# A change to a kernel

A Trainium2 kernel in raw Bass. Each change is traced through the code before it is run; then its result is given, and at the end why.

## The inputs

The reference program's inputs, by name, type and shape:

~~~text
dense_ctx: float32 [512, 16]
ids: int32 [512, 39]
tbl_0: float32 [1000, 16]
tbl_1: float32 [1250, 16]
tbl_2: float32 [1250, 16]
tbl_3: float32 [1250, 16]
tbl_4: float32 [12500, 16]
tbl_5: float32 [12500, 16]
tbl_6: float32 [125000, 16]
tbl_7: float32 [1000, 16]
tbl_8: float32 [1000, 16]
tbl_9: float32 [12500, 16]
tbl_10: float32 [125000, 16]
tbl_11: float32 [1000, 16]
tbl_12: float32 [1250, 16]
tbl_13: float32 [12500, 16]
tbl_14: float32 [1000, 16]
tbl_15: float32 [12500, 16]
tbl_16: float32 [1000, 16]
tbl_17: float32 [12500, 16]
tbl_18: float32 [12500, 16]
tbl_19: float32 [1000, 16]
tbl_20: float32 [125000, 16]
tbl_21: float32 [1000, 16]
tbl_22: float32 [12500, 16]
tbl_23: float32 [125000, 16]
tbl_24: float32 [1000, 16]
tbl_25: float32 [125000, 16]
tbl_26: float32 [12500, 16]
tbl_27: float32 [125000, 16]
tbl_28: float32 [125000, 16]
tbl_29: float32 [1250, 16]
tbl_30: float32 [125000, 16]
tbl_31: float32 [1000, 16]
tbl_32: float32 [1000, 16]
tbl_33: float32 [1000, 16]
tbl_34: float32 [12500, 16]
tbl_35: float32 [12500, 16]
tbl_36: float32 [125000, 16]
tbl_37: float32 [125000, 16]
tbl_38: float32 [12500, 16]
W_top1: float32 [400, 512]
b_top1: float32 [512]
W_top2: float32 [512, 256]
b_top2: float32 [256]
W_top3: float32 [256, 1]
L0_rec_f0: float32 [1521, 128]
L0_rec_f1: float32 [4992, 128]
L0_rec_f2: float32 [4992, 128]
~~~

## The kernel

This version passes the check below. Parts that the changes do not touch are left out, as marked.

~~~python
from contextlib import ExitStack
import concourse.bass as bass
import numpy as np
from concourse import mybir
F32 = mybir.dt.float32
F32R = mybir.dt.float32r
BF16 = mybir.dt.bfloat16
I32 = mybir.dt.int32
ALU = mybir.AluOpType
ACT = mybir.ActivationFunctionType
AX_X = mybir.AxisListType.X
P = 128
BATCH = 512
FIELDS = 39
D = 16
MAPS = 128
PARTS = 3
PF = PARTS * FIELDS
GROUPS = BATCH // P
CB = 32
CHUNKS = BATCH // CB
PER_GROUP = P // CB
N = CB * D
SHIFTS = (FIELDS + 1) // 2
PER_TILE = 3
T0 = -(-SHIFTS // PER_TILE)
FI, GJ = 10, 4
LONE, PAIR, WHOLE = 0, (1, 2), 3
CUTS = len(PAIR) + 1
AHEAD = 2
FQ, GQ = P // 32, P // GJ
SB = 8
SUBS = CB // SB
FG = FIELDS + 1
H1, H2 = 512, 256
HALF = BATCH // 2
FIRST_GATHERS = 12
ITEMS0 = T0 + 1 + AHEAD
ITEMS = T0 + 1 + FI
SMALL_ROWS = 8 * P
SMALL_TABLES = 8
def fold(rows):
    parts = max(n for n in range(1, P + 1) if rows % n == 0)
    return parts, rows // parts
def runs(fields):
    found = []
    for n, f in enumerate(fields):
        if found and found[-1][1] + found[-1][2] == f:
            found[-1] = (*found[-1][:2], found[-1][2] + 1)
        else:
            found.append((n, f, 1))
    return found
def tile_rows(t):
    return FIELDS * min(PER_TILE, SHIFTS - PER_TILE * t)
def build_program(nc, a):
# ... lines 56 to 61 left out
    x1_dram = nc.dram_tensor("x1_dram", [CHUNKS, MAPS, N], F32, kind="Internal").ap()
    with ExitStack() as ctx:
        def sb(name, shape, dt=F32):
            return ctx.enter_context(nc.sbuf_tensor(name, shape, dt))
        def bank(name, shape, dt=F32):
            return ctx.enter_context(nc.psum_tensor(name, shape, dt))
        def sem(name):
            return ctx.enter_context(nc.semaphore(name))
# ... lines 70 to 73 left out
        ident = sb("ident", [P, P])
        mask = sb("mask", [P, SB])
        row_numbers = {k: sb(f"row_numbers_{k}_sb", [P, k]) for k in sorted({k for _, k in folds})}
        w0 = sb("w0", [PER_TILE * FIELDS, T0, MAPS])
        w1_hi = sb("w1_hi", [P, FI, CUTS, MAPS], F32R)
        w1_lo = sb("w1_lo", [P, FI, CUTS, MAPS], F32R)
        w1_whole = sb("w1_whole", [P, FI, MAPS])
        w2 = sb("w2", [P, FIELDS, MAPS])
        ids = sb("ids_sb", [P, GROUPS, FIELDS], I32)
        ids_now = sb("ids_now", [P, FIELDS], I32)
        emb = sb("emb", [P, FIELDS, D])
        emb_parts = sb("emb_parts", [P, D, PF], BF16)
        x0_parts = sb("x0_parts", [PF, CHUNKS * SUBS, D, SB], BF16)
        x0_thrice = sb("x0_thrice", [PER_TILE * FIELDS, N])
        z0 = sb("z0", [PER_TILE * FIELDS, 2, N])
        x1 = sb("x1", [MAPS, N])
        x1_pat = sb("x1_pat", [P, 2, GJ, N])
        z1 = sb("z1", [P, 2, GJ - 1, N])
        z1_hi = sb("z1_hi", [P, 2, CUTS, N], F32R)
        z1_lo = sb("z1_lo", [P, 2, CUTS, N], F32R)
        x2 = sb("x2", [MAPS, SUBS, D * SB])
        x2_t = sb("x2_t", [P, SUBS, MAPS])
        x0_diag = sb("x0_diag", [P, SUBS, SB, FG])
        g_sum = sb("g_sum", [MAPS, FG, HALF + CB])
        out0 = sb("out0", [MAPS, BATCH])
        out1 = sb("out1", [MAPS, BATCH])
        out2 = sb("out2", [MAPS, BATCH])
        dense = sb("dense_sb", [P, GROUPS, D])
        bias1 = sb("bias1", [P, H1 // P])
        bias2 = sb("bias2", [P, H2 // P])
        wt3 = sb("wt3", [P, H2 // P])
        wt1 = x1_pat[:, 0, 0:3, :]
        wt1_dense = x1_pat[0:D, 0, 3, :]
        wt2 = x1_pat[:, 1, 0:2, :].rearrange("p a (k n) -> p (a k) n", k=2)
        z1_flat = z1[:, :, :, :].rearrange("p a j n -> p (a j) n")
        h1 = z1_flat[:, 0:H1 // P, :]
        h2 = z1_flat[:, H1 // P:H1 // P + H2 // P, :]
        dense_t = x1[0:D, :]
        y = x2[0:1, :, :].rearrange("o s n -> o (s n)")
        g_flat = g_sum[:, :, :].rearrange("g f b -> g (f b)")
        w1_raw = g_flat[:, 0:FI * GJ * MAPS].rearrange("p (f j m) -> p f j m", f=FI, j=GJ)
        w0_mirror = g_flat[0:PER_TILE * FIELDS, FI * GJ * MAPS:FI * GJ * MAPS + T0 * MAPS].rearrange(
            "p (t m) -> p t m", t=T0)
        x1_choice = x2[:, :, :].rearrange("p j (o q) -> p j o q", o=FQ)
# ... lines 118 to 121 left out
        pat = bank("pat", [P, 2, N])
        acc1 = bank("acc1", [MAPS, N])
        acc0 = bank("acc0", [MAPS, N])
        z1_lone = bank("z1_lone", [P, 2, N])
        misc = bank("misc", [P, 2, N])
        turned = misc[:, 0, :]
        sums = misc[:, 1, 0:SB * FG]
        tail_sums = [sums, z1_lone[:, 1, 0:SB * FG]]
        x0_t = turned[:, 0:SUBS * FIELDS].rearrange("p (s f) -> p s f", s=SUBS)
        x2t_ps = turned.rearrange("p (s m) -> p s m", s=SUBS)
        parts_t = misc[:, :, :].bitcast(BF16).rearrange("p a (d b) -> p (a d) b", b=P)
        h1_bank = [pat[:, 0, :], pat[:, 1, :], acc0[:], z1_lone[:, 0, :]]
        h2_bank = [misc[:, 0, :], misc[:, 1, :]]
        ids_bank = [pat[:, n // 4, P * (n % 4):P * (n % 4) + P] for n in range(len(small))]
        small_halves = [small[:len(small) // 2], small[len(small) // 2:]]
        chosen_half = [acc0, misc[:, 1, :]]
        def chosen(n, count=1):
            h = int(n >= len(small_halves[0]))
            n -= h * len(small_halves[0])
            return chosen_half[h][:, D * n:D * (n + count)]
        x1_first_bank = [acc1[:], misc[:, 0, :], misc[:, 1, :], z1_lone[:, 1, :]]
        y_bank = z1_lone[0:1, 1, :]
        consts_in = sem("consts_in")
# ... lines 145 to 177 left out
        l0_step = sem("l0_step")
        x1_ready = sem("x1_ready")
        choice_ready = sem("choice_ready")
        x1_first_made = sem("x1_first_made")
# ... lines 182 to 200 left out
        g_ready = sem("g_ready")
        g_kept = sem("g_kept")
        out2_done = sem("out2_done")
        out2_ready = sem("out2_ready")
        out1_ready = sem("out1_ready")
        h1_done = sem("h1_done")
        h1_ready = sem("h1_ready")
        h2_done = sem("h2_done")
        h2_ready = sem("h2_ready")
        y_done = sem("y_done")
        y_ready = sem("y_ready")
        y_out = sem("y_out")
        def at_least(eng, s, value):
            if not isinstance(value, int) or value > 0:
                eng.wait_ge(s, value)
        def is_first(c):
            return isinstance(c, int) and c == 0
        def over_chunks(eng, body, halfway):
            body(0, False, 1, 0, None)
            body(1, False, 1, 0, None)
            with eng.Fori(0, GROUPS - 2) as t:
                body(t * PER_GROUP + 2, False, t + 1, 0, t + 1)
                with eng.Fori(1, PER_GROUP) as q:
                    body(t * PER_GROUP + q + 2, False, t + 2, 0, None)
            halfway()
            body(CHUNKS - PER_GROUP - 2, False, GROUPS - 1, -HALF, GROUPS - 1)
            with eng.Fori(CHUNKS - PER_GROUP - 1, CHUNKS - 2) as c:
                body(c, False, GROUPS, -HALF, None)
            body(CHUNKS - 2, False, GROUPS, -HALF, None)
            body(CHUNKS - 1, True, GROUPS, -HALF, None)
        def shifts(i):
            return [0] if i == 0 else [t for t in (2 * i - 1, 2 * i) if t < T0]
        def order(last):
            fields = [("field", i + AHEAD) for i in range(FI - AHEAD if last else FI)]
            if last:
                return fields
            found = []
            for i, field in enumerate(fields):
                found.append(field)
                if i == 0:
                    found.append(("thrice", 0))
                found += [("shift", t) for t in shifts(i)]
            return found
        def pattern_ready(eng, c, last, what):
            n = order(last).index(what)
            at_least(eng, pat_ready, c * ITEMS + ITEMS0 + n + 1)
            return n % 2
        block = ctx.enter_context(nc.Block())
        @block.sync
        def _(sp):
# ... lines 251 to 261 left out
            for fq in range(FQ):
                fields = min(FI, FIELDS - FI * fq)
                sp.dma_start(w1_raw[32 * fq:32 * fq + 32, 0:fields, :, :].rearrange("p f j m -> p f (j m)"),
                             w1_rows[FI * fq:FI * fq + fields, :, :].rearrange("f q n -> q f n")).then_inc(w1_in, 16)
            sp.dma_start(w2[:], w2_rows).then_inc(w2_in, 16)
            with nc.allow_non_contiguous_dma(reason="a few hundred words"):
                sp.dma_start(bias1[:], a["b_top1"].rearrange("(k p) -> p k", p=P)).then_inc(small_in, 16)
                sp.dma_start(bias2[:], a["b_top2"].rearrange("(k p) -> p k", p=P)).then_inc(small_in, 16)
                sp.dma_start(wt3[:], a["W_top3"].rearrange("(k p) o -> p (k o)", p=P)).then_inc(small_in, 16)
            def spread(c):
                at_least(sp, x1_ready, c + 1)
                sp.dma_start(x1_dram[c], x1[:]).then_inc(x1_stored, 16)
                at_least(sp, x1_stored, 16 * c)
                if not (isinstance(c, int) and c == 1):
                    at_least(sp, z1_ready, FI * c - FI)
                for fq in range(FQ):
                    sp.dma_start(x1_pat[32 * fq:32 * fq + 32, c % 2, :, :].rearrange("q j n -> q (j n)"),
                                 x1_dram[c].rearrange("(q j) n -> q (j n)", j=GJ)).then_inc(x1_pat_in, 16)
            spread(1)
            with sp.Fori(2, CHUNKS) as c:
                spread(c)
            sp.wait_ge(z1_ready, FI * (CHUNKS - 1))
            sp.dma_start(wt1, a["W_top1"][0:3 * MAPS, :].rearrange("(k p) n -> p k n", p=P)).then_inc(wt1_in, 16)
            sp.dma_start(wt1_dense, a["W_top1"][3 * MAPS:3 * MAPS + D, :]).then_inc(wt1_in, 16)
            sp.wait_ge(z1_ready, FI * CHUNKS)
            sp.dma_start(wt2, a["W_top2"].rearrange("(k p) n -> p k n", p=P)).then_inc(wt2_in, 16)
            sp.wait_ge(y_ready, 1)
# ... lines 289 to 291 left out
        def _(pool):
            def stage_ids(t):
                if not is_first(t):
                    pool.wait_ge(gathered, t * (16 * FIELDS) - 16 * len(small))
                pool.tensor_copy(ids_now[:], ids[:, bass.ds(t, 1), :].rearrange("p o f -> p (o f)")).then_inc(ids_staged, 1)
                at_least(pool, ids_staged, t + 1)
                at_least(pool, split_step, t * 4)
            def gather(fields):
                for f in fields:
                    pool.indirect_dma_start(
                        out=emb[:, f, :], out_offset=None, in_=a[f"tbl_{f}"][:, :],
                        in_offset=bass.IndirectOffsetOnAxis(ap=ids_now[:, f:f + 1], axis=0),
                    ).then_inc(gathered, 16)
            def cut_pair(c, i):
                at_least(pool, pair_hi_ready, c * FI + i + 1)
                if not (is_first(c) and i < 2):
                    at_least(pool, pair_step, c * FI + (i - 1))
                pool.tensor_tensor(z1_lo[:, i % 2, 1:3, :], z1[:, i % 2, 0:2, :],
                                   z1_hi[:, i % 2, 1:3, :].bitcast(F32), ALU.subtract).then_inc(pair_lo_ready, 1)
            def body(c, last, fields):
                for i in range(FI):
                    if i + AHEAD < FI:
                        cut_pair(c, i + AHEAD)
                    elif not last:
                        cut_pair(c + 1, i + AHEAD - FI)
                    share = (2, 3, 3, 3, 0, 0, 1, 0, 1, 1)[i]
                    gather(fields[:share])
                    fields = fields[share:]
            def part_of(fields, q, n):
                size = -(-len(fields) // n)
                return fields[size * q:size * q + size]
# ... lines 323 to 344 left out
        def _(dve):
            def cut_embeddings(t, k):
                value = emb[:, :, :].rearrange("p f d -> p d f")
                part = [emb_parts[:, :, FIELDS * j:FIELDS * j + FIELDS] for j in range(PARTS)]
                if k == 0:
                    at_least(dve, gathered, t * (16 * FIELDS) + 16 * len(large))
                    at_least(dve, parts_turned, t)
                    dve.tensor_copy(part[0], value).then_inc(split_step, 1)
                elif k == 1:
                    at_least(dve, split_step, t * 4 + 1)
                    dve.tensor_tensor(value, value, part[0], ALU.subtract).then_inc(split_step, 1)
                elif k == 2:
                    at_least(dve, split_step, t * 4 + 2)
                    dve.tensor_copy(part[1], value).then_inc(split_step, 1)
                else:
                    at_least(dve, split_step, t * 4 + 3)
                    dve.tensor_tensor(part[2], value, part[1], ALU.subtract).then_inc(split_step, 1)
# ... lines 362 to 375 left out
            dve.tensor_copy(x0_diag[:, :, :, FIELDS], mask[:].rearrange("p (o b) -> p o b", o=1)
                            .to_broadcast([P, SUBS, SB])).then_inc(mask_set, 1)
            for j in range(GJ):
                dve.tensor_copy(x1_choice[:, j, :, :], ident[:].rearrange("p (o q j) -> p j o q", o=1, j=GJ)[:, j, :, :]
# ... lines 380 to 383 left out
            for k in range(4):
                cut_embeddings(0, k)
            def products0(c, t, bank_of):
                rows = tile_rows(t)
                if t == 0:
                    at_least(dve, thrice_ready, c + 1)
                if not (isinstance(c, int) and c == 0 and t < 2):
                    at_least(dve, l0_step, c * T0 + max(t - 1, 0))
                dve.tensor_tensor(z0[0:rows, t % 2, :], pat[0:rows, bank_of, :], x0_thrice[0:rows, :],
                                  ALU.mult).then_inc(z0_ready, 1)
            def products1(c, i, bank_of):
                early = is_first(c) and i < 2
                first = i == 0 and is_first(c)
                if first:
                    dve.wait_ge(x1_first_kept, 1)
                elif i == 0:
                    at_least(dve, x1_pat_in, c * (16 * FQ))
                if not early:
                    at_least(dve, lone_lo_ready, c * FI + (i - 1))
                dve.tensor_tensor(z1_lone[:, i % 2, :], pat[:, bank_of, :], x1_pat[:, c % 2, LONE, :],
                                  ALU.mult).then_inc(lone_ready, 1)
                if not early:
                    at_least(dve, pair_lo_ready, c * FI + (i - 1))
                    at_least(dve, whole_step, c * FI + (i - 1))
                if first:
                    dve.wait_ge(x1_first_kept, GJ)
                dve.tensor_tensor(z1[:, i % 2, :, :], pat[:, bank_of:bank_of + 1, :].to_broadcast([P, GJ - 1, N]),
                                  x1_pat[:, c % 2, PAIR[0]:WHOLE + 1, :], ALU.mult).then_inc(z1_ready, 1)
            def cut_lone(c, i):
                at_least(dve, lone_hi_ready, c * FI + i + 1)
                if not (is_first(c) and i < 2):
                    at_least(dve, l1_step, c * FI + (i - 1))
                dve.tensor_tensor(z1_lo[:, i % 2, LONE, :], z1_lone[:, i % 2, :],
                                  z1_hi[:, i % 2, LONE, :].bitcast(F32), ALU.subtract).then_inc(lone_lo_ready, 1)
            def sum_x1(c):
                at_least(dve, x1_ready, c + 1)
                dve.tensor_reduce(out0[:, bass.ds(c * CB, CB)].rearrange("m (s b) -> m s b", s=SUBS),
                                  x1[:].rearrange("m (s d b) -> m s b d", s=SUBS, d=D),
                                  AX_X, ALU.add).then_inc(out0_ready, 1)
            def diagonal(c, s):
                if s == 0:
                    at_least(dve, x0t_ready, c + 1)
                    at_least(dve, g_ready, c * SUBS)
                dve.tensor_tensor(
                    x0_diag[:, s, :, 0:FIELDS], x0_t[:, s:s + 1, :].to_broadcast([P, SB, FIELDS]),
                    mask[:].rearrange("p (b o) -> p b o", o=1).to_broadcast([P, SB, FIELDS]),
                    ALU.mult).then_inc(diag_ready, 1)
            for t in range(T0):
                dve.wait_ge(pat_ready, t + 2)
                products0(0, t, (t + 1) % 2)
            for i in range(AHEAD):
                dve.wait_ge(pat_ready, T0 + 2 + i)
                products1(0, i, (T0 + 1 + i) % 2)
            sum_x1(0)
            cut_lone(0, 0)
            def body(c, last, groups, place, group):
                for i in range(FI):
                    if not is_first(c):
                        for s in range(SUBS) if i == 4 else []:
                            diagonal(c - 1, s)
                    if i + AHEAD < FI:
                        products1(c, i + AHEAD, pattern_ready(dve, c, last, ("field", i + AHEAD)))
                    elif not last:
                        products1(c + 1, i + AHEAD - FI, pattern_ready(dve, c, last, ("field", i + AHEAD)))
                    now = [] if last else shifts(i)
                    if len(now) == 2:
                        products0(c + 1, now[0], pattern_ready(dve, c, last, ("shift", now[0])))
                    if i + 1 < FI:
                        cut_lone(c, i + 1)
                    elif not last:
                        cut_lone(c + 1, 0)
                    for t in now[-1:]:
                        products0(c + 1, t, pattern_ready(dve, c, last, ("shift", t)))
                    if group is not None and 1 <= i < 5:
                        cut_embeddings(group, i - 1)
                    if i == 6 and not last:
                        sum_x1(c + 1)
            over_chunks(dve, body, lambda: None)
            for s in range(SUBS):
                diagonal(CHUNKS - 1, s)
            dve.wait_ge(dense_turned, 1)
            dve.wait_ge(x1_stored, 16 * (CHUNKS - 1))
            dve.wait_ge(out0_ready, CHUNKS)
            dve.tensor_copy(dense_t, pat[0:D, 0, :]).then_inc(dense_kept, 1)
        @block.scalar
        def _(act):
            def keep_parts(t):
                at_least(act, parts_turned, t + 1)
                act.copy(x0_parts[:, bass.ds(t * (PER_GROUP * SUBS), PER_GROUP * SUBS), :, :],
                         parts_t[0:PF, :, :].rearrange("r d (s b) -> r s d b", b=SB)).then_inc(parts_kept, 1)
            def keep_thrice(c, bank_of):
                at_least(act, z0_ready, c * T0)
                act.copy(x0_thrice[:], pat[0:PER_TILE * FIELDS, bank_of, :]).then_inc(thrice_ready, 1)
            def keep_x1(c):
                at_least(act, l0_step, c * T0 + T0)
                at_least(act, x1_stored, c * 16 - 16)
                at_least(act, out0_ready, c)
                act.copy(x1[:], acc0[:]).then_inc(x1_ready, 1)
            def keep_x2(c):
                at_least(act, l1_step, c * FI + FI)
                at_least(act, x2_turned, c)
                act.copy(x2[:], acc1[:].rearrange("m (s n) -> m s n", s=SUBS)).then_inc(x2_ready, 1)
            def keep_x2_t(c):
                at_least(act, x2_turned, c + 1)
                at_least(act, g_ready, c * SUBS)
                act.copy(x2_t[:], x2t_ps).then_inc(x2t_ready, 1)
            def keep_g(c, s, place, bank_of=sums):
                at_least(act, g_ready, c * SUBS + s + 1)
                act.copy(g_sum[:, :, bass.ds(c * CB + (s * SB + place), SB)],
                         bank_of.rearrange("g (b f) -> g f b", b=SB)).then_inc(g_kept, 1)
            def high_pair(c, i):
                at_least(act, z1_ready, c * FI + i + 1)
                if not (is_first(c) and i < 2):
                    at_least(act, pair_high_step, c * FI + (i - 1))
                    at_least(act, pair_lo_ready, c * FI + (i - 1))
                act.copy(z1_hi[:, i % 2, 1:3, :], z1[:, i % 2, 0:2, :]).then_inc(pair_hi_ready, 1)
            def high_lone(c, i):
                at_least(act, lone_ready, c * FI + i + 1)
                if not (is_first(c) and i < 2):
                    at_least(act, l1_step, c * FI + (i - 1))
                act.copy(z1_hi[:, i % 2, LONE, :], z1_lone[:, i % 2, :]).then_inc(lone_hi_ready, 1)
            for f, (used, k), place in zip(small, folds, place_of):
                act.dma_start(tables[0:used, place:place + k * D],
                              a[f"tbl_{f}"].rearrange("(p k) d -> p (k d)", p=used)).then_inc(tables_in, 16)
            act.wait_ge(w1_in, 16 * FQ)
            act.wait_ge(w1_pad, 1)
            act.copy(w1_hi[:], w1_raw[:, :, 0:CUTS, :]).then_inc(w1_hi_ready, 1)
            act.copy(w1_whole[:], w1_raw[:, :, WHOLE, :]).then_inc(w1_whole_ready, 1)
            done = 0
            for fields in small_halves:
                act.wait_ge(chosen_ready, done + len(fields))
                for n, f, count in runs(fields):
                    act.copy(emb[:, f:f + count, :].rearrange("p f d -> p (f d)"),
                             chosen(done + n, count)).then_inc(chosen_kept, 1)
                done += len(fields)
            act.wait_ge(parts_turned, 1)
            act.copy(x0_parts[:, 0:SUBS, :, :],
                     parts_t[0:PF, :, 0:CB].rearrange("r d (s b) -> r s d b", b=SB)).then_inc(first_parts_kept, 1)
            act.wait_ge(pat_ready, 1)
            keep_thrice(0, 0)
            act.copy(x0_parts[:, SUBS:PER_GROUP * SUBS, :, :],
                     parts_t[0:PF, :, CB:P].rearrange("r d (s b) -> r s d b", b=SB)).then_inc(parts_kept, 1)
            keep_x1(0)
            for j in range(GJ):
                act.wait_ge(x1_first_made, j + 1)
                act.copy(x1_pat[:, 0, j, :], x1_first_bank[j]).then_inc(x1_first_kept, 1)
            high_lone(0, 0)
            for i in range(AHEAD):
                high_pair(0, i)
            def body(c, last, groups, place, group):
                for i in range(FI):
                    if i == 0 and not last:
                        keep_thrice(c + 1, pattern_ready(act, c, last, ("thrice", 0)))
                    if i + 1 < FI:
                        high_lone(c, i + 1)
                    elif not last:
                        high_lone(c + 1, 0)
                    if i == FI - 1:
                        keep_x2(c)
                    if i + AHEAD < FI:
                        high_pair(c, i + AHEAD)
                    elif not last:
                        high_pair(c + 1, i + AHEAD - FI)
                    if i == 4 and not is_first(c):
                        keep_x2_t(c - 1)
                    if i == 4 and not last:
                        keep_x1(c + 1)
                    if i == 5 and group is not None:
                        keep_parts(group)
                    if i - 6 in range(SUBS) and not is_first(c):
                        keep_g(c - 1, i - 6, place)
            def halfway():
                act.copy(out1[:, 0:HALF], g_sum[:, FIELDS, 0:HALF]).then_inc(out1_ready, 1)
                act.wait_ge(out1_ready, 1)
                act.wait_ge(out2_done, 1)
                act.copy(out2[:, 0:HALF], acc0[:, 0:HALF]).then_inc(out2_ready, 1)
            over_chunks(act, body, halfway)
            keep_x2_t(CHUNKS - 1)
            for s in range(SUBS):
                keep_g(CHUNKS - 1, s, -HALF, tail_sums[s % 2])
            act.wait_ge(g_kept, CHUNKS * SUBS)
            act.copy(out1[:, HALF + CB:BATCH], g_sum[:, FIELDS, CB:HALF]).then_inc(out1_ready, 1)
            act.copy(out1[:, HALF:HALF + CB], g_sum[:, FIELDS, HALF:HALF + CB]).then_inc(out1_ready, 1)
            act.wait_ge(out2_done, 2)
            act.copy(out2[:, HALF + CB:BATCH], acc1[:, 0:HALF - CB]).then_inc(out2_ready, 1)
            act.copy(out2[:, HALF:HALF + CB], acc1[:, HALF - CB:HALF]).then_inc(out2_ready, 1)
            act.wait_ge(small_in, 48)
            for m in range(H1 // P):
                act.wait_ge(h1_done, m + 1)
                act.activation(h1[:, m, :], h1_bank[m], ACT.Relu, bias=bias1[:, m:m + 1]).then_inc(h1_ready, 1)
            for m in range(H2 // P):
                act.wait_ge(h2_done, m + 1)
                act.activation(h2[:, m, :], h2_bank[m], ACT.Relu, bias=bias2[:, m:m + 1]).then_inc(h2_ready, 1)
            act.wait_ge(y_done, 1)
            act.copy(y, y_bank).then_inc(y_ready, 1)
        @block.tensor
        def _(pe):
            def turn_parts(t):
                at_least(pe, split_step, t * 4 + 4)
                if not is_first(t):
                    at_least(pe, g_kept, t * (PER_GROUP * SUBS) - (PER_GROUP - 1) * SUBS)
                    at_least(pe, x2t_ready, t * PER_GROUP - (PER_GROUP - 2))
                for d in range(D):
                    last = pe.transpose(parts_t[0:PF, d, :], emb_parts[:, d, :], ident_b[:])
                last.then_inc(parts_turned, 1)
            def parts(c):
                return x0_parts[:, bass.ds(c * SUBS, SUBS), :, :].rearrange("r s d b -> r (s d b)")
            def pattern(sel, c, bank_of):
                pe.matmul(pat[0:sel.shape[1], bank_of, :], sel, parts(c), start=True, stop=True).then_inc(pat_ready, 1)
            def body_pattern(c, last, what):
                n = order(last).index(what)
                if n >= 2:
                    before, k = order(last)[n - 2]
                    if before == "field":
                        at_least(pe, z1_ready, c * FI + k + 1)
                    elif before == "thrice":
                        at_least(pe, thrice_ready, c + 2)
                    else:
                        at_least(pe, z0_ready, c * T0 + (T0 + k + 1))
                else:
                    at_least(pe, z1_ready, c * FI + n + 1)
                kind, k = what
                if kind == "field":
                    pattern(sel_field[:, k % FI, :], c + k // FI, n % 2)
                elif kind == "thrice":
                    pattern(sel_shift[:, T0, :], c + 1, n % 2)
                else:
                    pattern(sel_shift[:, k, 0:tile_rows(k)], c + 1, n % 2)
            def layer0(c, t, halves=0):
                at_least(pe, z0_ready, c * T0 + t + 1)
                if t == 0:
                    at_least(pe, x1_ready, c)
                    if halves:
                        at_least(pe, out2_ready, halves)
                rows = tile_rows(t)
                pe.matmul(acc0[:], w0[0:rows, t, :], z0[0:rows, t % 2, :],
                          start=(t == 0), stop=(t == T0 - 1)).then_inc(l0_step, 1)
            def layer1_whole(c, i):
                at_least(pe, z1_ready, c * FI + i + 1)
                if i == 0:
                    at_least(pe, x2_ready, c)
                pe.matmul(acc1[:], w1_whole[:, i, :], z1[:, i % 2, 2, :],
                          start=(i == 0), stop=False).then_inc(whole_step, 1)
            def layer1_high(i, j):
                pe.matmul(acc1[:], w1_hi[:, i, j, :], z1_hi[:, i % 2, j, :], start=False, stop=False)
                return pe.matmul(acc1[:], w1_lo[:, i, j, :], z1_hi[:, i % 2, j, :], start=False, stop=False)
            def layer1_low(i, j, stop=False):
                return pe.matmul(acc1[:], w1_hi[:, i, j, :], z1_lo[:, i % 2, j, :], start=False, stop=stop)
            def layer1_pair_high(c, i, j):
                if j == PAIR[0]:
                    at_least(pe, pair_hi_ready, c * FI + i + 1)
                last = layer1_high(i, j)
                if j == PAIR[-1]:
                    last.then_inc(pair_high_step, 1)
            def layer1_pair_low(c, i):
                at_least(pe, pair_lo_ready, c * FI + i + 1)
                for j in PAIR:
                    last = layer1_low(i, j)
                last.then_inc(pair_step, 1)
            def layer1_lone(c, i):
                at_least(pe, lone_hi_ready, c * FI + i + 1)
                layer1_high(i, LONE)
                at_least(pe, lone_lo_ready, c * FI + i + 1)
                layer1_low(i, LONE, stop=(i == FI - 1)).then_inc(l1_step, 1)
            def turn_x0(c):
                at_least(pe, x2t_ready, c)
                for s in range(SUBS):
                    last = pe.matmul(x0_t[:, s, :],
                                     x0_parts[:, bass.ds(c * SUBS + s, 1), :, :].rearrange("r o d b -> r (o d b)"),
                                     sel_sum[:], start=True, stop=True)
                last.then_inc(x0t_ready, 1)
            def turn_x2(c):
                at_least(pe, x2_ready, c + 1)
                at_least(pe, diag_ready, c * SUBS + SUBS)
                for s in range(SUBS):
                    last = pe.transpose(x2t_ps[:, s, :], x2[:, s, :], ident[:])
                last.then_inc(x2_turned, 1)
            def sum_products(c, s, kept, into):
                if s == 0:
                    at_least(pe, x2t_ready, c + 1)
                at_least(pe, g_kept, kept)
                pe.matmul(into, x2_t[:, s, :],
                          x0_diag[:, s, :, :].rearrange("p b f -> p (b f)"), start=True, stop=True).then_inc(g_ready, 1)
            def layer2(acc, first):
                for f in range(FIELDS):
                    last = pe.matmul(acc[:, 0:HALF], w2[:, f, :], g_sum[:, f, first:first + HALF],
                                     start=(f == 0), stop=(f == FIELDS - 1))
                last.then_inc(out2_done, 1)
            pe.wait_ge(ident_in, 16)
            pe.wait_ge(small_ids_ready, 1)
            for n, f in enumerate(small):
                pe.matmul(ids_bank[n], small_ids[:, f:f + 1].to_broadcast([P, P]), ident[:],
                          start=True, stop=True).then_inc(ids_spread, 1)
            pe.wait_ge(tables_in, 16 * len(small))
            for n, (used, k) in enumerate(folds):
                pe.wait_ge(one_hot_ready, n + 1)
                for j in range(k):
                    place = place_of[n] + D * j
                    last = pe.matmul(chosen(n), one_hot[0:used, n % 3, j, :],
                                     tables[0:used, place:place + D], start=(j == 0), stop=(j == k - 1))
                last.then_inc(chosen_ready, 1)
            pe.wait_ge(consts_in, 80)
# ... lines 686 to 689 left out
            for t in range(T0):
# ... lines 691 to 695 left out
                if t >= 1:
                    layer0(0, t - 1)
            for i in range(AHEAD):
                pe.wait_ge(z0_ready, T0 - 1 + i)
                if i == 0:
                    pattern(sel_field[:, i, :], 0, (T0 + 1 + i) % 2)
                    layer0(0, T0 - 1)
                else:
                    pattern(sel_field[:, i, :], 0, (T0 + 1 + i) % 2)
            pe.wait_ge(choice_ready, GJ)
            pe.wait_ge(parts_kept, 1)
            pe.wait_ge(x1_ready, 1)
            for j in range(GJ):
                pe.matmul(x1_first_bank[j], x1_choice[:, j, :, :].rearrange("p o q -> p (o q)"), x1[:], start=True, stop=True).then_inc(x1_first_made, 1)
            pe.wait_ge(w1_whole_ready, 1)
            pe.wait_ge(w1_hi_ready, 1)
            pe.wait_ge(w1_lo_ready, 1)
            pe.wait_ge(mask_set, 1)
            def body(c, last, groups, place, group):
                for i in range(FI):
                    if i + AHEAD < FI or not last:
                        body_pattern(c, last, ("field", i + AHEAD))
                    if i == 0:
                        at_least(pe, parts_kept, groups)
                        if not last:
                            body_pattern(c, last, ("thrice", 0))
                        if not is_first(c):
                            turn_x0(c - 1)
                    layer1_whole(c, i)
                    now = [] if last else shifts(i)
                    before = [] if last or i == 0 else shifts(i - 1)
                    if i > 1:
                        for t in before:
                            layer0(c + 1, t)
                    layer1_pair_high(c, i, PAIR[0])
                    if len(now) == 2:
                        body_pattern(c, last, ("shift", now[0]))
                    layer1_pair_high(c, i, PAIR[1])
                    if i == 1 and not last:
                        layer0(c + 1, 0, halves=1 if place else 0)
                    layer1_pair_low(c, i)
                    if i == 5 and group is not None:
                        turn_parts(group)
                    if len(now) == 2:
                        body_pattern(c, last, ("shift", now[1]))
                    layer1_lone(c, i)
                    if len(now) == 1:
                        body_pattern(c, last, ("shift", now[0]))
                    if i == 4 and not is_first(c):
                        turn_x2(c - 1)
                    if i - 6 in range(SUBS) and not is_first(c):
                        if i == 6 and group is not None:
                            at_least(pe, parts_kept, group + 1)
                        sum_products(c - 1, i - 6, (c - 1) * SUBS + (i - 6), sums)
            def halfway():
                pe.wait_ge(w2_in, 16)
                pe.wait_ge(g_kept, CHUNKS // 2 * SUBS)
                layer2(acc0, 0)
            over_chunks(pe, body, halfway)
            turn_x0(CHUNKS - 1)
            pe.wait_ge(dense_in, 16)
            for t in range(GROUPS):
                last = pe.transpose(pat[0:D, 0, P * t:P * t + P], dense[:, t, :], ident[:])
            last.then_inc(dense_turned, 1)
            pe.wait_ge(wt1_in, 32)
            pe.wait_ge(out0_ready, CHUNKS)
            def top1_out0(m):
                pe.matmul(h1_bank[m], wt1[:, 0, P * m:P * m + P], out0[:], start=True, stop=False)
            def top1_dense(m):
                pe.matmul(h1_bank[m], wt1_dense[:, P * m:P * m + P], dense_t, start=False, stop=False)
            for m in range(1, H1 // P):
                top1_out0(m)
            turn_x2(CHUNKS - 1)
            pe.wait_ge(dense_kept, 1)
            top1_dense(1)
            top1_dense(2)
            before = (CHUNKS - 1) * SUBS
            sum_products(CHUNKS - 1, 0, before, tail_sums[0])
            sum_products(CHUNKS - 1, 1, before, tail_sums[1])
            top1_out0(0)
            sum_products(CHUNKS - 1, 2, before + 1, tail_sums[0])
            top1_dense(0)
            sum_products(CHUNKS - 1, 3, before + 2, tail_sums[1])
            top1_dense(3)
            pe.wait_ge(g_kept, CHUNKS * SUBS)
            layer2(acc1, CB)
            pe.wait_ge(out1_ready, 3)
            for m in range(H1 // P):
                pe.matmul(h1_bank[m], wt1[:, 1, P * m:P * m + P], out1[:], start=False, stop=False)
            pe.wait_ge(out2_ready, 3)
            for m in range(H1 // P):
                pe.matmul(h1_bank[m], wt1[:, 2, P * m:P * m + P], out2[:], start=False, stop=True).then_inc(h1_done, 1)
            pe.wait_ge(wt2_in, 16)
            for k in range(H1 // P):
                pe.wait_ge(h1_ready, k + 1)
                for m in range(H2 // P):
                    mm = pe.matmul(h2_bank[m], wt2[:, k, P * m:P * m + P], h1[:, k, :],
                                   start=(k == 0), stop=(k == H1 // P - 1))
                    if k == H1 // P - 1:
                        mm.then_inc(h2_done, 1)
            pe.wait_ge(small_in, 48)
            for k in range(H2 // P):
# ... lines 798 to 816 left out
def shift_rows():
    upper = np.full((PER_TILE * FIELDS, T0), -1)
    lower = np.full((PER_TILE * FIELDS, T0), -1)
    for s in range(SHIFTS):
        for g in range(FIELDS):
            row, t, h = FIELDS * (s % PER_TILE) + g, s // PER_TILE, (g + s) % FIELDS
            upper[row, t] = g * FIELDS + h
            if s:
                lower[row, t] = h * FIELDS + g
    return upper, lower
def kernel(**inputs):
    import concourse.bacc as bacc
    import ml_dtypes
    from concourse.bass_utils import run_bass_kernel_spmd
# ... lines 831 to 836 left out
    arrays["mask"] = np.tile(np.eye(SB, dtype=np.float32), (P // SB, 1))
# ... lines 838 to 841 left out
    for name, rows in zip(("w0_upper", "w0_lower"), shift_rows()):
        laid = np.zeros((*rows.shape, MAPS), w0_rows.dtype)
        laid[rows >= 0] = w0_rows[rows[rows >= 0]]
        arrays[name] = laid
    nc = bacc.Bacc("TRN2", target_bir_lowering=False, num_devices=1)
    a = {name: nc.dram_tensor(f"in_{name}", value.shape, mybir.dt.from_np(value.dtype), kind="ExternalInput").ap()
         for name, value in arrays.items()}
    a["out"] = nc.dram_tensor("out_y", (BATCH, 1), F32, kind="ExternalOutput").ap()
# ... lines 850 to 853 left out
~~~

## The check

Each version is built for the chip and then run in the instruction-level simulator with its race detector on. The run must end, and the outputs must be finite and agree with the reference within bounds. A version can fail by a data race, a semaphore race, a deadlock, NaN or inf, wrong values, a read of memory that it has not written, or a refusal by the build. The simulator fills memory that was never written with NaN and refuses most reads of bytes that still belong to an earlier tile.

## Change 1, to the kernel above

~~~diff
--- before.py
+++ after.py
@@ -33,7 +33,7 @@
 SUBS = CB // SB
 FG = FIELDS + 1
 H1, H2 = 512, 256
-HALF = BATCH // 2
+SET = P
 FIRST_GATHERS = 12
 ITEMS0 = T0 + 1 + AHEAD
 ITEMS = T0 + 1 + FI
@@ -94,7 +94,7 @@
         x2 = sb("x2", [MAPS, SUBS, D * SB])
         x2_t = sb("x2_t", [P, SUBS, MAPS])
         x0_diag = sb("x0_diag", [P, SUBS, SB, FG])
-        g_sum = sb("g_sum", [MAPS, FG, HALF + CB])
+        g_sum = sb("g_sum", [MAPS, FG, SET + CB])
         out0 = sb("out0", [MAPS, BATCH])
         out1 = sb("out1", [MAPS, BATCH])
         out2 = sb("out2", [MAPS, BATCH])
@@ -215,19 +215,16 @@
                 eng.wait_ge(s, value)
         def is_first(c):
             return isinstance(c, int) and c == 0
-        def over_chunks(eng, body, halfway):
-            body(0, False, 1, 0, None)
-            body(1, False, 1, 0, None)
-            with eng.Fori(0, GROUPS - 2) as t:
+        def over_chunks(eng, body, after_set):
+            body(0, False, 1, None, None)
+            body(1, False, 1, PER_GROUP, None)
+            with eng.Fori(0, GROUPS - 1) as t:
                 body(t * PER_GROUP + 2, False, t + 1, 0, t + 1)
                 with eng.Fori(1, PER_GROUP) as q:
-                    body(t * PER_GROUP + q + 2, False, t + 2, 0, None)
-            halfway()
-            body(CHUNKS - PER_GROUP - 2, False, GROUPS - 1, -HALF, GROUPS - 1)
-            with eng.Fori(CHUNKS - PER_GROUP - 1, CHUNKS - 2) as c:
-                body(c, False, GROUPS, -HALF, None)
-            body(CHUNKS - 2, False, GROUPS, -HALF, None)
-            body(CHUNKS - 1, True, GROUPS, -HALF, None)
+                    body(t * PER_GROUP + q + 2, False, t + 2, q, None)
+                after_set(t)
+            body(CHUNKS - 2, False, GROUPS, 1, None)
+            body(CHUNKS - 1, True, GROUPS, 2, None)
         def shifts(i):
             return [0] if i == 0 else [t for t in (2 * i - 1, 2 * i) if t < T0]
         def order(last):
@@ -436,7 +433,7 @@
                 products1(0, i, (T0 + 1 + i) % 2)
             sum_x1(0)
             cut_lone(0, 0)
-            def body(c, last, groups, place, group):
+            def body(c, last, groups, slot, group):
                 for i in range(FI):
                     if not is_first(c):
                         for s in range(SUBS) if i == 4 else []:
@@ -458,7 +455,7 @@
                         cut_embeddings(group, i - 1)
                     if i == 6 and not last:
                         sum_x1(c + 1)
-            over_chunks(dve, body, lambda: None)
+            over_chunks(dve, body, lambda t: None)
             for s in range(SUBS):
                 diagonal(CHUNKS - 1, s)
             dve.wait_ge(dense_turned, 1)
@@ -487,9 +484,9 @@
                 at_least(act, x2_turned, c + 1)
                 at_least(act, g_ready, c * SUBS)
                 act.copy(x2_t[:], x2t_ps).then_inc(x2t_ready, 1)
-            def keep_g(c, s, place, bank_of=sums):
+            def keep_g(c, s, slot, bank_of=sums):
                 at_least(act, g_ready, c * SUBS + s + 1)
-                act.copy(g_sum[:, :, bass.ds(c * CB + (s * SB + place), SB)],
+                act.copy(g_sum[:, :, bass.ds(slot * CB + s * SB, SB)],
                          bank_of.rearrange("g (b f) -> g f b", b=SB)).then_inc(g_kept, 1)
             def high_pair(c, i):
                 at_least(act, z1_ready, c * FI + i + 1)
@@ -530,7 +527,7 @@
             high_lone(0, 0)
             for i in range(AHEAD):
                 high_pair(0, i)
-            def body(c, last, groups, place, group):
+            def body(c, last, groups, slot, group):
                 for i in range(FI):
                     if i == 0 and not last:
                         keep_thrice(c + 1, pattern_ready(act, c, last, ("thrice", 0)))
@@ -551,22 +548,22 @@
                     if i == 5 and group is not None:
                         keep_parts(group)
                     if i - 6 in range(SUBS) and not is_first(c):
-                        keep_g(c - 1, i - 6, place)
-            def halfway():
-                act.copy(out1[:, 0:HALF], g_sum[:, FIELDS, 0:HALF]).then_inc(out1_ready, 1)
-                act.wait_ge(out1_ready, 1)
-                act.wait_ge(out2_done, 1)
-                act.copy(out2[:, 0:HALF], acc0[:, 0:HALF]).then_inc(out2_ready, 1)
-            over_chunks(act, body, halfway)
+                        keep_g(c - 1, i - 6, slot)
+            def after_set(t):
+                act.copy(out1[:, bass.ds(t * SET + CB, SET)], g_sum[:, FIELDS, 0:SET]).then_inc(out1_ready, 1)
+                at_least(act, out1_ready, t + 1)
+                at_least(act, out2_done, t + 1)
+                act.copy(out2[:, bass.ds(t * SET + CB, SET)], acc0[:, 0:SET]).then_inc(out2_ready, 1)
+            over_chunks(act, body, after_set)
             keep_x2_t(CHUNKS - 1)
             for s in range(SUBS):
-                keep_g(CHUNKS - 1, s, -HALF, tail_sums[s % 2])
+                keep_g(CHUNKS - 1, s, 3, tail_sums[s % 2])
             act.wait_ge(g_kept, CHUNKS * SUBS)
-            act.copy(out1[:, HALF + CB:BATCH], g_sum[:, FIELDS, CB:HALF]).then_inc(out1_ready, 1)
-            act.copy(out1[:, HALF:HALF + CB], g_sum[:, FIELDS, HALF:HALF + CB]).then_inc(out1_ready, 1)
-            act.wait_ge(out2_done, 2)
-            act.copy(out2[:, HALF + CB:BATCH], acc1[:, 0:HALF - CB]).then_inc(out2_ready, 1)
-            act.copy(out2[:, HALF:HALF + CB], acc1[:, HALF - CB:HALF]).then_inc(out2_ready, 1)
+            act.copy(out1[:, BATCH - 3 * CB:BATCH], g_sum[:, FIELDS, CB:SET]).then_inc(out1_ready, 1)
+            act.copy(out1[:, 0:CB], g_sum[:, FIELDS, SET:SET + CB]).then_inc(out1_ready, 1)
+            act.wait_ge(out2_done, GROUPS)
+            act.copy(out2[:, BATCH - 3 * CB:BATCH], acc1[:, 0:3 * CB]).then_inc(out2_ready, 1)
+            act.copy(out2[:, 0:CB], acc1[:, 3 * CB:SET]).then_inc(out2_ready, 1)
             act.wait_ge(small_in, 48)
             for m in range(H1 // P):
                 act.wait_ge(h1_done, m + 1)
@@ -609,12 +606,10 @@
                     pattern(sel_shift[:, T0, :], c + 1, n % 2)
                 else:
                     pattern(sel_shift[:, k, 0:tile_rows(k)], c + 1, n % 2)
-            def layer0(c, t, halves=0):
+            def layer0(c, t):
                 at_least(pe, z0_ready, c * T0 + t + 1)
                 if t == 0:
                     at_least(pe, x1_ready, c)
-                    if halves:
-                        at_least(pe, out2_ready, halves)
                 rows = tile_rows(t)
                 pe.matmul(acc0[:], w0[0:rows, t, :], z0[0:rows, t % 2, :],
                           start=(t == 0), stop=(t == T0 - 1)).then_inc(l0_step, 1)
@@ -666,7 +661,7 @@
                           x0_diag[:, s, :, :].rearrange("p b f -> p (b f)"), start=True, stop=True).then_inc(g_ready, 1)
             def layer2(acc, first):
                 for f in range(FIELDS):
-                    last = pe.matmul(acc[:, 0:HALF], w2[:, f, :], g_sum[:, f, first:first + HALF],
+                    last = pe.matmul(acc[:, 0:SET], w2[:, f, :], g_sum[:, f, first:first + SET],
                                      start=(f == 0), stop=(f == FIELDS - 1))
                 last.then_inc(out2_done, 1)
             pe.wait_ge(ident_in, 16)
@@ -711,7 +706,7 @@
             pe.wait_ge(w1_hi_ready, 1)
             pe.wait_ge(w1_lo_ready, 1)
             pe.wait_ge(mask_set, 1)
-            def body(c, last, groups, place, group):
+            def body(c, last, groups, slot, group):
                 for i in range(FI):
                     if i + AHEAD < FI or not last:
                         body_pattern(c, last, ("field", i + AHEAD))
@@ -732,7 +727,7 @@
                         body_pattern(c, last, ("shift", now[0]))
                     layer1_pair_high(c, i, PAIR[1])
                     if i == 1 and not last:
-                        layer0(c + 1, 0, halves=1 if place else 0)
+                        layer0(c + 1, 0)
                     layer1_pair_low(c, i)
                     if i == 5 and group is not None:
                         turn_parts(group)
@@ -747,11 +742,12 @@
                         if i == 6 and group is not None:
                             at_least(pe, parts_kept, group + 1)
                         sum_products(c - 1, i - 6, (c - 1) * SUBS + (i - 6), sums)
-            def halfway():
+            def after_set(t):
                 pe.wait_ge(w2_in, 16)
-                pe.wait_ge(g_kept, CHUNKS // 2 * SUBS)
+                at_least(pe, g_kept, t * (PER_GROUP * SUBS) + (PER_GROUP + 1) * SUBS)
+                at_least(pe, x1_ready, t * PER_GROUP + (PER_GROUP + 3))
                 layer2(acc0, 0)
-            over_chunks(pe, body, halfway)
+            over_chunks(pe, body, after_set)
             turn_x0(CHUNKS - 1)
             pe.wait_ge(dense_in, 16)
             for t in range(GROUPS):
@@ -779,10 +775,10 @@
             top1_dense(3)
             pe.wait_ge(g_kept, CHUNKS * SUBS)
             layer2(acc1, CB)
-            pe.wait_ge(out1_ready, 3)
+            pe.wait_ge(out1_ready, GROUPS + 1)
             for m in range(H1 // P):
                 pe.matmul(h1_bank[m], wt1[:, 1, P * m:P * m + P], out1[:], start=False, stop=False)
-            pe.wait_ge(out2_ready, 3)
+            pe.wait_ge(out2_ready, GROUPS + 1)
             for m in range(H1 // P):
                 pe.matmul(h1_bank[m], wt1[:, 2, P * m:P * m + P], out2[:], start=False, stop=True).then_inc(h1_done, 1)
             pe.wait_ge(wt2_in, 16)
~~~

### Trace

1. The diff, hunk by hunk.
- `HALF` (256) becomes `SET = P` (128). `g_sum` shrinks from [128, 40, 288] to [128, 40, 160].
- `over_chunks`: the outer loop runs three trips, with `after_set(t)` inside it; chunks 14 and 15 follow. `place` becomes `slot`.
- DVE: a rename and a one-argument lambda.
- `keep_g`: the column is now `slot * CB + s * SB`.
- ACT `after_set(t)`: `out1` is copied from `g_sum`, then `out2` from `acc0`; semaphores `out1_ready`, `out2_done`, `out2_ready`.
- ACT tail: slot 3, new column ranges, `out2_done` at `GROUPS`.
- PE `layer0` loses `at_least(pe, out2_ready, halves)`.
- PE `layer2` is 128 columns wide; `after_set(t)` waits on `w2_in`, `g_kept`, `x1_ready`. The final waits become `GROUPS + 1`.

2. Chunk coverage. The calls are body(0), body(1), then for t = 0: c = 2 and 3..5; t = 1: 6..9; t = 2: 10..13; then 14, 15. All 16 appear once. Group arguments are 1, 2, 3 at c = 2, 6, 10, as before. The `groups` values at c = 10, 11..13, 14 and 15 are 3, 4, 4 and 4, again as before. Nothing is skipped.

3. Slots. Body c keeps products of c-1.
- body(1): chunk 0 goes to slot 4, columns 128..159, inside width 160.
- t = 0: c = 2, 3, 4, 5 put chunks 1, 2, 3, 4 in slots 0..3.
- t = 2: chunks 9..12.
- body(14) and body(15): chunks 13, 14 in slots 1, 2; the tail puts 15 in slot 3.

`out1[:, bass.ds(t * SET + CB, SET)]` covers 32..159, 160..287 and 288..415, which are chunks 1..4, 5..8 and 9..12. The tail's `layer2(acc1, CB)` reads columns 32..159, chunks 13, 14, 15, 0. Output columns 416..511 take `acc1[:, 0:96]`, and 0..31 take `acc1[:, 96:128]`. The indices are right.

4. Do the views over `g_sum` still fit? The row is 40 × 160 = 6400 words. `w1_raw` takes 10 × 4 × 128 = 5120; `w0_mirror` ends at 5120 + 7 × 128 = 6016. Both fit. Lines 118 to 121, where further views may be made, are left out, so any other view is undecided. The first `keep_g` follows PE's waits on `w1_hi_ready` and `w1_lo_ready` through `g_ready`, so it does not overwrite staged weights still being split.

5. Counts.
- PE at t = 0 wants `g_kept` ≥ 0 + 5 × 4 = 20: chunks 0..4, which ACT finishes in body(5). At t = 2 it wants 32 + 20 = 52: chunks 0..12, finished in body(13).
- `x1_ready` ≥ 4t + 7: body(4t + 5) calls `keep_x1(4t + 6)`, making exactly 4t + 7.
- `out2_done`: 3 + 1 = 4 = `GROUPS`. `out1_ready`: 3 + 2 = 5; `out2_ready`: 3 + 2 = 5.

ACT waits for PE's `layer2` only after its own body and `out1` copy are issued, and PE needs nothing later from ACT to reach it. No cycle.

6. The wait removed from `layer0`: can PE overwrite `acc0` while ACT still copies `out2` from it? Take t = 0. PE goes to body(6), and at i == 1 runs `layer0(7, 0)`. That waits for `z0_ready` ≥ 50. The DVE product behind it, `products0(7, 0)`, waits for `thrice_ready` ≥ 8, incremented by `keep_thrice(7)`, which ACT issues in body(6) after the `out2` copy. The Trainium skill's page on TensorE calls ACT's queue strict FIFO, and the copy and `keep_thrice` are full engine instructions, so that increment comes behind the copy. For t = 2 the same chain runs through body(14), `keep_thrice(15)` and `layer0(15, 0)`. This path carries an order through `thrice_ready` and `z0_ready`.

7. `layer2(acc0, 0)` writing `acc0` after `keep_x1`: `x1_ready` ≥ 7 at t = 0 covers chunk 6, whose last layer 0 matmul filled `acc0` in body(5). The new wait closes it. For t = 1, the earlier `out2` copy precedes later `keep_x1` calls, which PE also waits on.

8. Reuse of `g_sum` slots. Slot 0 is rewritten by `keep_g(5, 0, 0)` in body(6). PE's reads end at `out2_done` = 1, which ACT waits for in `after_set(0)`; ACT's own read ends at `out1_ready` = 1, also waited for. This write-after-read is covered for every t.

9. Read after write on ACT. The first statement of `after_set(t)` is
`act.copy(out1[:, bass.ds(t * SET + CB, SET)], g_sum[:, FIELDS, 0:SET])`, with no wait before it. What did ACT write last? In body(5), i == 9, the order is `high_lone(6, 0)`, `keep_x2(5)`, `high_pair(6, 1)`, `keep_g(4, 3, 3)`. The last writes `g_sum[:, :, 120:128]`, including row `FIELDS`. The very next engine instruction reads `g_sum[:, 39, 0:128]`, columns 120..127 among them.

10. Does some earlier wait cover it? ACT's wait for `g_ready` ≥ 4 × 4 + 3 + 1 = 20 stands before the write. PE's product for s = 3 waited for `g_kept` ≥ 19, so the earlier 19 keeps are known complete through it. The 20th is not. PE's wait on `g_kept` ≥ 20 is on another engine, and ACT learns of it only through `out2_done`, after the `out1` copy. A loop's branch is sequencer work and waits for no engine completion.

11. Is program order on one engine enough? The Trainium skill's VectorE page reports that a same-engine read-after-write with no semaphore was read stale, naming a ScalarE accumulator output used by the next op, and that AWS's compiler treats such a pair as needing a semaphore. FIFO start order does not give visibility of the written bytes. The tail has the matching wait: `act.wait_ge(g_kept, CHUNKS * SUBS)` before its `out1` copies.

12. Was the hazard there before? The old `halfway` followed body(9), whose last keep was chunk 8 in columns 280..287, while the copy read 0..255. Its newest bytes were chunk 7's, kept one body earlier and covered by the `g_kept`/`g_ready` exchange. The new layout makes the last written slot part of the read.

13. Remaining places. The `out2` copy waits for `out2_done` ≥ t + 1, so its PSUM source is complete. `sums` is in `misc`, a different bank from `acc0`. `bass.ds` ends at 288 + 128 = 416, within 512.

14. Weighing. Layout, counts and the removed `out2_ready` wait all hold. The fault is the unordered pair `keep_g(4t + 4, 3, 3)` and the `out1` copy on ACT, first met at t = 0 after body(5), and present on every schedule since no wait lies between. The forecast is that the race detector reports a read of `g_sum` unordered with its write. The left-out lines could hide another fault but cannot add a wait here.

Verdict before the run: it fails with a data race (chance of passing: 7 in 100).

### Result

The version failed with a data race.

~~~text
RaceCondition: Single-core race (core 0)
READ(g_sum) without proper synchronization with prior op WRITE(g_sum) which is Activation instruction #192, but this READ is only synchronized with Activation instructions through #188.
Prior Instruction I-2501 : ACT TensorCopy out=[dt.float32@g_sum_set:R[Activation_tmp_2506][[6400, 128], [160, 40], [1, 8]]] in=[dt.float32@misc_set+512:[[1024, 128], [1, 40], [40, 8]]]  update:S[g_kept]++1
Current Instruction I-2510 : ACT TensorCopy out=[dt.float32@out1_set:R[Activation_tmp_2517][[512, 128], [1, 128]]] in=[dt.float32@g_sum_set+6240:[[6400, 128], [1, 128]]]  update:S[out1_ready]++1
~~~

## Trying a fix

Steps 9 and 10 found it. I-2501, Activation #192, is the twentieth `keep_g`; I-2510 is the `out1` copy, whose offset 6240 is row 39 × 160. Synchronization through #188 reaches only the nineteenth keep. ACT must wait for the twentieth `g_kept` increment, and its counterpart on every trip.

~~~diff
--- before.py
+++ after.py
@@ -551,4 +551,5 @@
                         keep_g(c - 1, i - 6, slot)
             def after_set(t):
+                at_least(act, g_kept, t * (PER_GROUP * SUBS) + (PER_GROUP + 1) * SUBS)
                 act.copy(out1[:, bass.ds(t * SET + CB, SET)], g_sum[:, FIELDS, 0:SET]).then_inc(out1_ready, 1)
                 at_least(act, out1_ready, t + 1)
~~~

The wait asks for 20, 36 and 52, exactly the keeps ACT has issued by each `after_set`, so it orders the copy behind all of them and cannot deadlock: those keeps need nothing issued later. The tail already waits for 64. What remains is the removed `out2_ready` wait, whose replacement chain through `thrice_ready` and `z0_ready` looks sound but has not yet run, and reuse of slots on later trips. Chance of passing: 90 in 100.

The patched version passed the check.

The pass confirms that the one wait orders the `out1` copy on all three trips, and the run showed no second fault; the patched version was not run on a chip. The patch cures the fault and keeps the whole change. It gives up only the overlap of the last keep with the start of that copy. The tail already has its own wait, and the printed code shows no other place to mend.

## Why change 1 failed

The deciding rule, applied by the race detector and supported by the Trainium skill's VectorE page, is that issue order on one engine does not order a read after a write. Before the change the columns read were older than the newest keep, so the `g_kept`/`g_ready` exchange covered them.

Chip damage is unclear: the page measured stale same-engine reads, but this pattern was not run on a chip.

The trace in hindsight. The verdict was right, and by the true cause. Steps 9, 10 and 11 decided it, and they hold. Step 12 correctly names the old protection.

The patched version passes with `layer0` still lacking its `out2_ready` wait, which bears out step 6 in the simulator. The same pass shows no fault in the slots, counts and ranges of steps 3, 5, 7 and 8. Step 4 rested partly on left-out lines, both for other views of `g_sum` and for who raises `w1_lo_ready`.

To carry over. When a buffer is shrunk, its slots are reordered or a read of it is moved, check whether a same-engine read that used to avoid the most recently written slot now includes it. If it does, look for a wait or an explicit drain before the read that can pass only after that write has completed, such as a wait on the write's own semaphore or through another engine that waited for it.
